# A change to a kernel

A Trainium2 kernel in Tile. Each change is traced through the code before it is run; then its result is given, and at the end why.

## The inputs

From the reference program:

~~~python
kernel_name = 'mk_recurrent_d1_jaxref_r2_1e5ea2'
~~~

The reference program's inputs, by name, type and shape:

~~~text
L0_attn_x: float32 [16, 1024, 512]
L0_attn_W_el: float32 [512, 24]
L0_attn_b_el: float32 [24]
L0_attn_W_le: float32 [24, 512]
L0_attn_b_le: float32 [512]
L0_ffn_router_w: float32 [8, 512]
L0_ffn_expert_weights: float32 [8, 512, 512]
~~~

## The kernel

This version passes the check below. Parts that the changes do not touch are left out, as marked.

~~~python
import math
from contextlib import ExitStack
import concourse.bass as bass
import concourse.tile as tile
from concourse import mybir
from concourse._compat import with_exitstack
F32 = mybir.dt.float32
BF16 = mybir.dt.bfloat16
U32 = mybir.dt.uint32
U16 = mybir.dt.uint16
I32 = mybir.dt.int32
AF = mybir.ActivationFunctionType
ALU = mybir.AluOpType
AX = mybir.AxisListType
ET = mybir.EngineType
P = 128
PSUM = bass.MemoryType.PSUM
DRAM = bass.MemoryType.DRAM
NPAIR = 28
W0, W1, BIAS, MEAN, SCALE, TOKEN, BITS, META = range(8)
ENTRY = META
IN_RANGE = "worked out on the chip from counts that add up to the number of tokens"
def pairs_of(ne=8):
    near = [(a, (a + d) % ne) for d in range(1, ne // 2) for a in range(ne)]
    return [tuple(sorted(k)) for k in near] + [(a, a + ne // 2) for a in range(ne // 2)]
# ... lines 26 to 39 left out
):
    nc = tc.nc
    E = x.shape[-1]
    H = E // 2
    NE = expert_w.shape[0]
    L = w_lat.shape[2] - NE
    KC = E // P
    TPT = 4
    BLK = TPT * P
    xf = x.rearrange("b s e -> (b s) e")
    of = out.rearrange("b s e -> (b s) e")
    N = xf.shape[0]
    NT = N // P
    NB = N // BLK
    EPS = 1e-5
    X = L + NE
    Q = E // 4
    XQ = X + Q
    WY = 2 * XQ
    C = X
    NREST = NPAIR - 1
    NPURE = NT - NREST
    NITEM = 2 * NREST + NE - 1
    SOON = 80
    PARTS_OF = (30, NPURE - 30)
    assert PARTS_OF[0] <= SOON - NREST
    const = ctx.enter_context(tc.tile_pool(name="const", bufs=1))
    bt = ctx.enter_context(tc.tile_pool(name="bt", bufs=1))
    dram = ctx.enter_context(tc.tile_pool(name="dram", bufs=1, space=DRAM))
    lists = dram.tile([NPAIR * N, ENTRY], I32, name="lists")
    yd = dram.tile([N, E], F32, name="yd")
    ed = dram.tile([NITEM * P, E], F32, name="ed")
    ident = const.tile([P, P], F32, name="ident")
    ident_b = const.tile([P, P], BF16, name="ident_b")
    wle3 = const.tile([96, E], BF16, name="wle3")
    w_sb = const.tile([P, NE, KC, E], F32, name="w_sb")
    small = ctx.enter_context(tc.tile_pool(name="small", bufs=3))
    mid = ctx.enter_context(tc.tile_pool(name="mid", bufs=1))
    p1c = ctx.enter_context(tc.tile_pool(name="p1c", bufs=1))
    ps_g = ctx.enter_context(tc.tile_pool(name="ps_g", bufs=2, space=PSUM))
    own = ctx.enter_context(tc.tile_pool(name="own", bufs=1))
    p1 = ExitStack()
    xin = p1.enter_context(tc.tile_pool(name="xin", bufs=5))
    front = p1.enter_context(tc.tile_pool(name="front", bufs=2))
    work = p1.enter_context(tc.tile_pool(name="work", bufs=2))
    sp = p1.enter_context(tc.tile_pool(name="sp", bufs=1))
    cs = sp.tile([P, X + Q], F32, name="cs")
    cd = sp.tile([P, X + Q], F32, name="cd")
    cm = sp.tile([P, 2, H + X], F32, name="cm")
    negb = p1c.tile([P, L], F32, name="negb")
    tri = p1c.tile([P, P], F32, name="tri")
    tri_b = p1c.tile([P, P], BF16, name="tri_b")
    ones_b = p1c.tile([P, P], BF16, name="ones_b")
    ones_f = p1c.tile([1, P], F32, name="ones_f")
    iota_e = p1c.tile([P, NE], F32, name="iota_e")
    cum = p1c.tile([P, NPAIR], BF16, name="cum")
    tok = p1c.tile([P, NT], I32, name="tok")
    eps = p1c.tile([P, 1], F32, name="eps")
    NR = 8 * NPAIR + NE
    ord_sb = p1c.tile([NPAIR, orders.shape[1]], F32, name="ord_sb")
    upto_o = ord_sb[:, 0:NPAIR]
    at = NPAIR
# ... lines 102 to 106 left out
    row_sb = p1c.tile([P, rows.shape[0]], F32, name="row_sb")
# ... lines 108 to 112 left out
    bit_i = p1c.tile([P, 32], I32, name="bit_i")
    ht_b = p1c.tile([TPT * L, TPT * 12], BF16, name="ht_b")
    def load_block(b: int):
        xt = xin.tile([P, TPT, E], F32, name="xt")
        nc.sync.dma_start(
            out=xt, in_=xf[b * BLK : (b + 1) * BLK, :].rearrange("(p j) e -> p j e", p=P)
        )
        return xt
    bas = w_sb[:, NE - 2, 0:2, :].rearrange("p a (b n) -> p (a b) n", b=2)
    gbas = w_sb[:, NE - 2, 2:4, :].rearrange("p a (b n) -> p (a b) n", b=2)
    wl = w_sb[0:96, NE - 3, 2, :]
    wh = w_sb[0:96, NE - 3, 3, :]
    lat = sp.tile([P, KC, X], F32, name="lat")
    ht = sp.tile([TPT * L, TPT * 12], F32, name="ht")
    scales = (2, 4, 8, 16, 32)
    lx = [math.log(sc) for sc in scales]
    NS, HW = len(scales), 2 * E // P
    head = sp.tile([P, HW], F32, name="head")
# ... lines 131 to 147 left out
    def constants():
        v, g = nc.vector, nc.gpsimd
        ki = sp.tile([P, KC + HW], I32, name="ki")
# ... lines 151 to 153 left out
        st.all = sp.tile([P, P], F32, name="all")
        st.own = sp.tile([P, P], F32, name="own")
# ... lines 156 to 159 left out
        kf = sp.tile([P, KC + HW], F32, name="kf")
        v.tensor_copy(kf, ki)
        st.wide = sp.tile([P, NS - 1, HW], F32, name="wide")
        st.part = sp.tile([P, NS - 1, HW], F32, name="part")
        for i, sc in enumerate(scales[:-1]):
            n = float(sc * sc)
            v.tensor_scalar(st.wide[:, i, :], kf[:, KC:], n, None, ALU.is_lt)
            v.tensor_scalar(st.part[:, i, :], st.wide[:, i, :], 1.0 / n, None, ALU.mult)
        n = float(NS)
        den = n * sum(x_ * x_ for x_ in lx) - sum(lx) ** 2
        st.slope = sp.tile([P, NS], F32, name="slope")
# ... lines 171 to 174 left out
    def arguments():
        v, kf = nc.vector, st.kf
        kr = sp.tile([P, KC], F32, name="kr")
        v.tensor_scalar(kr, kf, -1.0, float(E), ALU.mult, ALU.add)
        ka = sp.tile([P, KC], F32, name="ka")
        v.tensor_tensor(ka, kf, kr, ALU.min)
        v.tensor_scalar(ka, ka, 1.0 / E, 1e-8, ALU.mult, ALU.add)
        st.by1 = sp.tile([P, 2, KC], F32, name="by1")
        st.by0 = sp.tile([P, 2, KC], F32, name="by0")
# ... lines 184 to 188 left out
    def more_constants():
        v, g = nc.vector, nc.gpsimd
        g.iota(tok, pattern=[[BLK, NB], [1, TPT]], base=0, channel_multiplier=TPT)
        g.iota(ti, pattern=[[0, 1]], base=0, channel_multiplier=1)
        g.iota(qi, pattern=[[P, NITEM]], base=0, channel_multiplier=1)
        g.memset(ioff, 0)
        g.memset(ones_b, 1.0)
        g.memset(cum, 0.0)
        g.memset(ones_f, 1.0)
        for e in range(NE):
            g.memset(iota_e[:, e : e + 1], float(e))
    def setup():
        v = nc.vector
        cut = sp.tile([P, NS - 1, HW], F32, name="cut")
        sums = sp.tile([P, NS], F32, name="sums")
        every = head.unsqueeze(1)
        v.tensor_mul(cut, st.part, every.to_broadcast([P, NS - 1, HW]))
        v.tensor_reduce(sums[:, 0 : NS - 1], cut, AX.X, ALU.add)
        v.tensor_reduce(sums[:, NS - 1 :], head, AX.X, ALU.add)
# ... lines 208 to 213 left out
        above = sp.tile([P, NS, HW], F32, name="above")
# ... lines 215 to 219 left out
        cnt = sp.tile([P, NS], F32, name="cnt")
        v.tensor_reduce(cnt, above, AX.X, ALU.add)
        nc.tensor.matmul(pn, st.all, cnt, start=True, stop=True)
        ly = sp.tile([P, NS], F32, name="ly")
        v.tensor_scalar(ly, pn, 1.0, None, ALU.max)
        for py in pys:
            v.memset(py[:, 1, X + H : WY], 0.0)
        nc.scalar.activation(ly, ly, AF.Ln)
        nc.scalar.preload_act_table(AF.Sin)
        dim = sp.tile([P, 1], F32, name="dim")
        v.scalar_tensor_tensor(ly, ly, 1.0, st.slope, ALU.mult, ALU.mult, accum_out=dim)
        v.tensor_scalar(dim, dim, 1.0, 2.0, ALU.max, ALU.min)
        d2 = sp.tile([P, 1], F32, name="d2")
        v.tensor_scalar(d2, dim, 0.2, None, ALU.mult)
        arg = sp.tile([P, 2, KC], F32, name="arg")
        v.tensor_scalar(arg, st.by1, d2, dim, ALU.add, ALU.mult)
        v.tensor_add(arg, arg, st.by0)
        sn = sp.tile([P, 2, KC], F32, name="sn")
        nc.scalar.activation(sn, arg, AF.Sin)
        nc.scalar.preload_act_table_set("natural_log_exp_and_others")
        wp = sp.tile([P, 2, X], F32, name="wp")
        wt = sp.tile([P, KC, X], F32, name="wt")
# ... lines 242 to 244 left out
        gain = sp.tile([P, KC], F32, name="gain")
        v.tensor_mul(gain, sn[:, 0, :], sn[:, 1, :])
        for c in range(KC):
            n_ = Q if c < 2 else H
            v.tensor_scalar(
                gbas[:, c, 0:n_], bas[:, c, 0:n_], gain[:, c : c + 1], None, ALU.mult
# ... lines 251 to 268 left out
        spread(1)
        nc.scalar.copy(cs[:, X:], pys[0][:, 0, 0:Q])
        nc.scalar.copy(cd[:, X:], pys[0][:, 1, 0:Q])
        v.tensor_scalar(cs[:, L:X], wt[:, 0, L:], 0.25, None, ALU.mult)
        v.tensor_scalar(cd[:, L:X], wt[:, 1, L:], 0.25, None, ALU.mult)
        v.tensor_scalar(cm[:, :, H + L :], wt[:, 2:4, L:], 0.5, None, ALU.mult)
        spread(2)
        nc.scalar.copy(cm[:, :, 0:H], pys[1][:, :, 0:H])
        transpose(0)
        pw = ps_g.tile([P, 512], F32, name="pg")[:, 0 : KC * L].rearrange(
# ... lines 279 to 291 left out
        begin()
        nc.scalar.copy(cs[:, 0:L], pw[:, 0, :])
        nc.scalar.copy(cd[:, 0:L], pw[:, 1, :])
        nc.scalar.copy(cm[:, :, H : H + L], pw[:, 2:4, :])
        middle()
        transpose(1)
# ... lines 298 to 302 left out
    def setup_code():
        v = nc.vector
        term = sp.tile([96, E], BF16, name="term")
        def kept(k):
            r = slice(32 * k, 32 * k + 32)
            v.tensor_copy(
                by_turns(wle3[r, 0:H]), term[r, 0:H].rearrange("p (a q c) -> p a q c", a=2, c=C)
            )
            v.tensor_copy(wle3[r, H:E], term[r, H:E])
# ... lines 312 to 337 left out
    GT = 2 * TPT
    NG = NT // GT
    AHEAD_S, AHEAD_L = 11, 17
    PBUFS = AHEAD_S + 1
    RT = 2 * GT
    rounds = [(t, RT) for t in range(0, NT, RT)]
    xts = {}
    ps_t = p1.enter_context(tc.tile_pool(name="ps_t", bufs=2, space=PSUM))
    ps_y = p1.enter_context(tc.tile_pool(name="ps_y", bufs=2, space=PSUM))
    pys = [ps_y.tile([P, 2, 512], F32, name=f"py{i}", bufs=1) for i in range(2)]
    recs = [p1c.tile([P, 2 * GT, META], F32, name=f"rec{i}") for i in range(4)]
    rev = p1c.tile([P, NE], F32, name="rev")
    base_b = p1c.tile([1, NPAIR], BF16, name="base_b")
    ti = mid.tile([P, 1], I32, name="ti")
    tf = mid.tile([P, 1], F32, name="tf")
    qi = mid.tile([P, NITEM], I32, name="qi")
# ... lines 354 to 360 left out
    def total(g: int):
        k, j = groups[g // GT], g % GT
        if j == 0:
            k.sum = small.tile([P, GT], F32, name="sum")
            k.sq2 = small.tile([P, GT], F32, name="sq2")
        xr = xts[g // TPT][:, g % TPT, :]
        ps[g] = front.tile([P, H], F32, name="pp", bufs=PBUFS)
# ... lines 368 to 375 left out
    def level():
        while means:
            k, js = means.pop()
            nc.scalar.activation(k.rec[:, js, MEAN], k.sum[:, js], AF.Copy, scale=-4.0 / E)
    def spread(g: int):
        k, j = groups[g // GT], g % GT
        no = work.tile([P, E], BF16, name="no", bufs=2)
        nc.scalar.activation(
            no, xts[g // TPT][:, g % TPT, :], AF.Square, bias=k.sum[:, j : j + 1],
            scale=-float(E), accum_out=k.sq2[:, j : j + 1],
        )
    def scale(s: int, js=slice(0, 8)):
# ... lines 388 to 391 left out
        def made(name):
            return small.tile([P, GT], F32, name=name, bufs=2)[:, js]
        def a():
            o.ln = made("ln")
            nc.scalar.activation(o.ln, k.sq2[:, js], AF.Ln, bias=eps, scale=per)
            o.v = made("ln_v")
            nc.vector.tensor_scalar(o.v, k.sq2[:, js], -0.5 * per, -0.5 * EPS, ALU.mult, ALU.add)
        def b():
            nc.scalar.activation(o.ln, o.ln, AF.Exp, scale=-0.5)
            o.sq = made("ln_sq")
            nc.scalar.activation(o.sq, o.ln, AF.Square)
        def c():
            nc.vector.tensor_mul(o.v, o.sq, o.v)
            nc.vector.scalar_tensor_tensor(r, o.v, 1.5, o.ln, ALU.add, ALU.mult)
        return [a, b, c]
    def fold(g: int):
        k, j = groups[g // GT], g % GT
        xr = xts[g // TPT][:, g % TPT, :]
        p = ps.pop(g)
        sd = front.tile([P, H], F32, name="sd")
        nc.vector.scalar_tensor_tensor(
            sd[:, 0:Q], p[:, 0:Q], k.rec[:, j, MEAN : MEAN + 1], p[:, Q:H], ALU.add, ALU.add
        )
        nc.vector.tensor_sub(sd[:, Q:H], p[:, 0:Q], p[:, Q:H])
        m = front.tile([P, H], F32, name="mm")
        nc.vector.tensor_sub(m, xr[:, 0:H], xr[:, H:E])
        pms[g] = sd, m
    def transpose(g: int):
        pm = pms.pop(g)
        pt = ps_t.tile([P, KC, P], F32, name="pt")
        for c in range(KC):
            nc.tensor.transpose(pt[:, c, :], pm[c // 2][:, c % 2 * P : (c % 2 + 1) * P], ident)
        pmts[g] = front.tile([P, KC, P], F32, name="pmt", bufs=2)
        nc.scalar.copy(pmts[g], pt)
    def by_turns(a):
        return a.rearrange("p (q a c) -> p a q c", a=2, c=C)
    def y_room(g: int):
        b = g // TPT
        if g % TPT == 0:
            ybs[b] = work.tile([P, TPT, 2, WY], F32, name="yb", bufs=2)
        return ybs[b][:, g % TPT, :]
# ... lines 433 to 435 left out
        py = pys[g % 2]
# ... lines 437 to 451 left out
    def store(b: int):
        nc.sync.dma_start(
            out=yd[b * BLK : (b + 1) * BLK, :].rearrange("(p j) n -> p j n", p=P),
            in_=ybs[b].rearrange("p j h n -> p j (h n)")[:, :, 2 * X : 2 * X + E],
        )
    def take_ex(b: int, first: int = 0, past: int = TPT):
        s, a = b * TPT // GT, b * TPT % GT
        k = groups[s]
        if s % 2:
            k.ex = groups[s - 1].wide[:, GT:]
        elif a + first == 0:
            k.wide = small.tile([P, 2 * GT, X], F32, name="ex", bufs=2)
            k.ex = k.wide[:, 0:GT]
        to = k.ex[:, a + first : a + past]
        y = ybs[b][:, first:past]
        nc.vector.tensor_add(to, y[:, :, 0, 0:X], y[:, :, 0, X : 2 * X])
        nc.vector.tensor_add(to, to, y[:, :, 1, H : H + X])
    def code(s: int):
        k = groups[s]
        def bits():
            k.bits = small.tile([P, GT, L], BF16, name="bits", bufs=2)
            nc.vector.tensor_tensor(
                k.bits, k.ex[:, :, 0:L], negb.unsqueeze(1).to_broadcast([P, GT, L]), ALU.is_gt
            )
        def turn_bits(h):
            if h == 0:
                k.bt = small.tile([TPT * L, GT // TPT, P], BF16, name="bt", bufs=2)
            pg = ps_g.tile([P, 512], F32, name="pg")[0 : TPT * L, 0:P]
            nc.tensor.matmul(
                pg, k.bits[:, h : h + TPT, :].rearrange("p j l -> p (j l)"), ident_b, start=True, stop=True
            )
            nc.scalar.copy(k.bt[:, h // TPT, :], pg)
        def syndrome():
            pg = ps_g.tile([P, 512], F32, name="pg")[:, 0 : GT * 12]
            k.pg = pg.rearrange("p (j n) -> p j n", n=12)
            for h in range(GT // TPT):
                nc.tensor.matmul(
                    pg[:, h * TPT * 12 : (h + 1) * TPT * 12], k.bt[:, h, :], ht_b,
                    start=True, stop=True,
                )
        def correct():
            syn = small.tile([P, GT, 12], F32, name="syn")
            nc.vector.tensor_scalar(syn, k.pg, 0.5, None, ALU.is_gt)
            w = small.tile([P, GT], F32, name="w")
            nc.vector.tensor_reduce(w, syn, AX.X, ALU.add)
            fix = small.tile([P, GT, 12], BF16, name="fix")
# ... lines 498 to 503 left out
            worth = small.tile([P, GT, L], F32, name="worth", bufs=1)
# ... lines 505 to 518 left out
    def route(n: int):
        t0, S = rounds[n]
        SN = [P, S, NE]
        st = Group()
        def new(name, shape, dt=F32):
            full = [P, {S: 2 * GT}.get(shape[1], shape[1])] + list(shape[2:])
            made = small.tile(full, dt, name=name, bufs=4 if name == "dst" else 1)
            return made[:, 0 : shape[1]]
        def wide(a):
            return a.unsqueeze(2).to_broadcast(SN)
        rv = rev.unsqueeze(1).to_broadcast(SN)
        v = nc.vector
        def begin():
            s, j = t0 // GT, t0 % GT
            st.ex = groups[s].wide[:, j : j + S]
            st.rec = recs[(t0 // (2 * GT)) % 4][:, t0 % (2 * GT) : t0 % (2 * GT) + S, :]
            st.mx = st.m1 = new("mx", [P, S])
            v.tensor_reduce(st.mx, st.ex[:, :, L:X], AX.X, ALU.max)
            v.tensor_copy(st.rec.bitcast(I32)[:, :, TOKEN], tok[:, t0 : t0 + S])
        def shift():
            st.pb = new("pb", SN)
            v.tensor_tensor(st.pb, st.ex[:, :, L:X], wide(st.mx), ALU.subtract)
            nc.scalar.activation(st.pb, st.pb, AF.Exp)
        def total():
            st.sm = new("sm", [P, S])
            st.den = new("den", [P, S])
            st.ch = small.tile([P, 2, S], F32, name="ch", bufs=1)
            st.wt = small.tile([P, 2, S], F32, name="wt2", bufs=1)
            v.tensor_reduce(st.sm, st.pb, AX.X, ALU.add)
        def largest(src, hot):
            def b():
                st.eq = new("eq", SN)
                v.tensor_tensor(st.eq, src(), wide(st.mx), ALU.is_equal)
            def d():
                st.at = new("at" + hot, [P, S])
                setattr(st, "at" + hot, st.at)
                v.tensor_reduce(st.at, st.eq, AX.X, ALU.max)
            def e():
                setattr(st, hot, new(hot, SN))
                v.tensor_tensor(getattr(st, hot), rv, wide(st.at), ALU.is_equal)
            return [b, lambda: v.tensor_mul(st.eq, st.eq, rv), d, e]
        def rest():
            st.pr = new("pr", SN)
            v.scalar_tensor_tensor(
                st.pr, st.hot1, -1e30, st.ex[:, :, L:X], ALU.mult, ALU.add
            )
        def second():
            st.mx = new("m", [P, S])
            v.tensor_reduce(st.mx, st.pr, AX.X, ALU.max)
        ops = [begin, shift]
        ops += largest(lambda: st.ex[:, :, L:X], "hot1")
        ops += [rest, second] + largest(lambda: st.pr, "hot2")
        def chosen():
            st.sel = new("sel", [P, S, NE + NE // 2], BF16)
            v.tensor_add(st.sel[:, :, 0:NE], st.hot1, st.hot2)
            v.tensor_copy(st.sel[:, :, NE:], st.sel[:, :, 0 : NE // 2])
        def behind():
            st.p2 = new("p2", [P, S])
            v.tensor_tensor(st.p2, st.mx, st.m1, ALU.subtract)
            nc.scalar.activation(st.p2, st.p2, AF.Exp)
# ... lines 579 to 588 left out
        def pair(d, at):
            if d == 1:
                st.oh = new("oh", [P, S, NPAIR], BF16)
            n = min(NE, NPAIR - at)
            v.tensor_mul(
                st.oh[:, :, at : at + n], st.sel[:, :, 0:n], st.sel[:, :, d : d + n]
            )
        for d in range(1, NE // 2 + 1):
            ops.append(lambda d=d: pair(d, (d - 1) * NE))
        A = S // 4
        def quads():
            st.q4 = small.tile([P, 4, NPAIR], BF16, name="q4", bufs=1)[:, 0:A]
            o4 = st.oh.rearrange("p (a b) k -> p a b k", b=4)
            two = small.tile([P, 4, 2, NPAIR], BF16, name="q2", bufs=1)[:, 0:A]
            v.tensor_add(two, o4[:, :, 0:2, :], o4[:, :, 2:4, :])
            v.tensor_add(st.q4, two[:, :, 0, :], two[:, :, 1, :])
        def rank():
            pr = ps_g.tile([P, 512], F32, name="pg")[:, 0 : S * NPAIR]
# ... lines 607 to 635 left out
        def place():
            st.pl = new("pl", [P, S, NPAIR])
            v.tensor_mul(st.pl, st.pk, st.oh)
        def where():
            st.dst = new("dst", [P, S], I32)
            with nc.allow_low_precision("whole numbers"):
                v.tensor_reduce(st.dst, st.pl, AX.X, ALU.add)
        def scatter(j):
            assert groups[(t0 + j) // GT].packed
            dma = nc.gpsimd.indirect_dma_start(
                out=lists,
                out_offset=bass.IndirectOffsetOnAxis(ap=st.dst[:, j : j + 1], axis=0),
                in_=st.rec.bitcast(I32)[:, j, 0:ENTRY],
                in_offset=None,
                bounds_check=NPAIR * N - 1,
                oob_is_err=False,
            )
            tc.declare_no_dep(dma.ins, group="lists", reason="rows of their own")
            tc.add_to_no_dep_group("lists", dma.ins)
        def more():
            st.mo = small.tile([P, NPAIR], F32, name="mo", bufs=1)
            v.tensor_reduce(st.mo, st.q4.rearrange("p a k -> p k a"), AX.X, ALU.add)
        def weigh():
            v.tensor_mul(st.wt, st.ch, st.den.unsqueeze(1).to_broadcast([P, 2, S]))
        def biases():
            v.tensor_mul(st.ch, st.ch, st.wt)
        def swap():
            st.lo = new("lo", [P, S])
            v.tensor_tensor(st.lo, st.athot1, st.athot2, ALU.is_gt)
            v.tensor_sub(st.den, st.wt[:, 0, :], st.wt[:, 1, :])
# ... lines 666 to 679 left out
    def load_expert(e: int):
        nc.sync.dma_start(
            out=w_sb[:, e, :, :], in_=expert_w[e].rearrange("(c p) o -> p c o", p=P)
        )
    qf = bt.tile([P, NITEM], F32, name="qf")
    toks = [bt.tile([P, n], I32, name=f"toks{i}") for i, n in enumerate(PARTS_OF)]
    masks = [bt.tile([P, n], I32, name=f"masks{i}") for i, n in enumerate(PARTS_OF)]
    stats = [bt.tile([P, TOKEN, n], F32, name=f"stats{i}") for i, n in enumerate(PARTS_OF)]
    woff = [bt.tile([1, 2 * P], I32, name=f"woff{i}") for i in range(2)]
    qc = bt.tile([P, NITEM], F32, name="qc")
    ioff = bt.tile([1, 64], I32, name="ioff")
    row_r = bt.tile([P, NR], F32, name="row_r")
    adr_i = bt.tile([P, NITEM], I32, name="adr_i")
    adr_r = bt.tile([P, 3, NREST], I32, name="adr_r")
    md = Group()
    MAGIC = 12582912.0
    def floors(to, src, shift):
        nc.vector.tensor_scalar(to, src, shift, 1.0 / P, ALU.add, ALU.mult)
        nc.vector.tensor_scalar(to, to, MAGIC, -MAGIC, ALU.add, ALU.add)
    def whole_ops(part: int):
        k = Group()
        n = PARTS_OF[part]
        due = 0
        def lengths():
            nonlocal due
            due = thrown[0] + len(scatters)
            k.pc = ps_g.tile([P, 512], F32, name="pg")[0:NPAIR, 0:P]
            nc.tensor.matmul(k.pc, cum, ones_b, start=True, stop=True)
        def full():
            md.full = mid.tile([NPAIR, P], F32, name="full", bufs=2)
            floors(md.full, k.pc, 0.5 - P / 2)
            md.cnt = mid.tile([NPAIR, P], F32, name="cntk")
            nc.vector.tensor_copy(md.cnt, k.pc)
        def rows_():
            k.po = ps_g.tile([P, 512], F32, name="pg")[:, 0 : 2 * NPAIR]
            nc.tensor.matmul(k.po, md.full, whole_o[:, 0, :], start=True, stop=False)
            if part:
                nc.tensor.matmul(k.po, md.h, whole_o[:, 1, :], start=False, stop=False)
            nc.tensor.matmul(k.po, ones_f, whole_o[0:1, 2, :], start=False, stop=True)
        def where():
            start = mid.tile([P, 2 * NPAIR], F32, name="starts")
            nc.vector.tensor_copy(start, k.po)
            scr = mid.tile([P, NPAIR], F32, name="scr")
            k.at = mid.tile([P, 3], F32, name="at3")
            for i, st_ in enumerate((start[:, NPAIR:], steplo_r, stephi_r)):
                nc.vector.scalar_tensor_tensor(
                    scr, start[:, 0:NPAIR], tf, st_, ALU.is_le, ALU.mult,
                    accum_out=k.at[:, i : i + 1],
                )
            k.idx = mid.tile([P, 1], I32, name="idx")
            nc.vector.tensor_add(k.idx, k.at[:, 0:1], tf)
        def experts():
            k.pi = ps_g.tile([P, 512], F32, name="pg")[0:1, 0 : 2 * P]
            for h in range(2):
                nc.tensor.matmul(
                    k.pi[:, h * P : (h + 1) * P], k.at[:, 1 + h : 2 + h], ident,
                    start=True, stop=True,
                )
        def fetch():
            if thrown[0] < due:
                return False
            nc.vector.tensor_copy(woff[part], k.pi)
            k.tt = mid.tile([P, P, ENTRY], I32, name="tt")
            nc.gpsimd.indirect_dma_start(
# ... lines 744 to 750 left out
        def apart():
            k.tf = mid.tile([P, ENTRY, P], F32, name="ttf")
            nc.vector.tensor_copy(
                k.tf[0:n, 0:TOKEN, :],
                k.tt.bitcast(F32)[0:n, :, 0:TOKEN].rearrange("t c o -> t o c"),
            )
            nc.vector.tensor_copy(
                k.tf[0:n, TOKEN:, :], k.tt[0:n, :, TOKEN:].rearrange("t c o -> t o c")
            )
        def turned():
            k.pt = ps_g.tile([P, 512], F32, name="pg")[:, 0 : ENTRY * n].rearrange(
                "p (o t) -> p o t", o=ENTRY
            )
            for o in range(ENTRY):
                nc.tensor.transpose(k.pt[:, o, :], k.tf[0:n, o, :], ident[0:n, 0:n])
        def kept():
            nc.vector.tensor_copy(toks[part], k.pt[:, TOKEN, :])
            nc.vector.tensor_copy(masks[part], k.pt[:, BITS, :])
            nc.vector.tensor_copy(stats[part], k.pt[:, 0:TOKEN, :])
            nc.vector.tensor_scalar(
                stats[part][:, MEAN, :], stats[part][:, MEAN, :], -0.25, None, ALU.mult
            )
            ready.add(("whole", part))
        def upto():
            k.ph = ps_g.tile([P, 512], F32, name="pg")[0:NPAIR, 0:P]
            nc.tensor.matmul(k.ph, upto_o, md.full, start=True, stop=True)
        def bounded():
            if part == 0:
                md.h = mid.tile([NPAIR, P], F32, name="h")
                nc.vector.tensor_scalar(md.h, k.ph, float(n), None, ALU.min)
            else:
                more = mid.tile([NPAIR, P], F32, name="more")
                nc.vector.tensor_sub(more, k.ph, md.h)
                nc.vector.scalar_tensor_tensor(
                    md.h, more, float(n), md.h, ALU.min, ALU.add
                )
        aside.extend([None, lengths, None, full, None, rows_, None, where, upto, None, bounded])
        aside.extend([experts, None, fetch, None, None, apart, None, turned, None, kept])
    ready = set()
    def rest_b():
        pl = md.pl = ps_g.tile([P, 512], F32, name="pg")[0:NE, 0:P]
        nc.tensor.matmul(pl, len_o[:, 0:NE], md.cnt, start=True, stop=False)
        nc.tensor.matmul(pl, len_o[:, NE:], md.h, start=False, stop=True)
    def rest_c():
        md.c = mid.tile([NE, P], F32, name="c")
        floors(md.c, md.pl, P / 2 - 0.5)
    def rest_d():
        pr = md.pr = ps_g.tile([P, 512], F32, name="pg")[:, 0:NR]
        nc.tensor.matmul(pr, md.cnt, rows_o[:, 0, :], start=True, stop=False)
        nc.tensor.matmul(pr, md.h, rows_o[:, 1, :], start=False, stop=False)
        nc.tensor.matmul(pr, md.c, rows_o[0:NE, 2, :], start=False, stop=False)
        nc.tensor.matmul(pr, ones_f, rows_o[0:1, 3, :], start=False, stop=True)
    def rest_e():
        nc.vector.tensor_copy(row_r, md.pr)
    SEG = NE * (NE - 1)
# ... lines 806 to 809 left out
    GI = 8
    def item_ends(room):
        starts = first_i.rearrange("p (e k) -> p e k", e=NE)[:, :, 0]
        end = mid.tile([P, NE], F32, name="end")
# ... lines 814 to 822 left out
        nc.vector.tensor_mul(cmp, cmp, end.unsqueeze(1).to_broadcast([P, NITEM, NE]))
        nc.vector.tensor_reduce(qc, cmp, AX.X, ALU.max)
        nc.vector.scalar_tensor_tensor(qc, qc, -1.0, qf, ALU.add, ALU.min)
    def item_adr(j: int, room):
        n = min(GI, NITEM - j)
        cmp = room[:, 0 : n * SEG].rearrange("p (g k) -> p g k", k=SEG)
        jump = room[:, GI * SEG : GI * SEG + n]
# ... lines 830 to 839 left out
    def item_experts(room):
        cmp = room[0:1, 0 : NITEM * (NE - 1)].rearrange("p (g k) -> p g k", k=NE - 1)
        starts = first_i.rearrange("p (e k) -> p e k", e=NE)[0:1, 1:, 0]
        nc.vector.tensor_tensor(
            cmp,
            qf[0:1, :].unsqueeze(2).to_broadcast([1, NITEM, NE - 1]),
            starts.unsqueeze(1).to_broadcast([1, NITEM, NE - 1]),
            ALU.is_ge,
        )
        with nc.allow_low_precision("whole numbers"):
            nc.vector.tensor_reduce(ioff[:, 0:NITEM], cmp, AX.X, ALU.add)
        ready.add("experts")
    def rest_adr(i: int, room, first, past):
        n = past - first
        cmp = room[:, 0 : n * NPAIR].rearrange("p (g k) -> p g k", k=NPAIR)
        jump = room[:, GI * SEG : GI * SEG + n]
        q = qf[:, first:past]
        nc.vector.tensor_tensor(
            cmp,
            q.unsqueeze(2).to_broadcast([P, n, NPAIR]),
            first_r.unsqueeze(1).to_broadcast([P, n, NPAIR]),
            ALU.is_ge,
        )
        step = row_r[:, (1 + i) * NPAIR : (2 + i) * NPAIR]
        nc.vector.tensor_mul(cmp, cmp, step.unsqueeze(1).to_broadcast([P, n, NPAIR]))
        nc.vector.tensor_reduce(jump, cmp, AX.X, ALU.add)
        nc.vector.tensor_add(adr_r[:, i, first:past], jump, q)
        ready.add(("rest", i, first > 0))
    routes, now, aside, thrown = [], [], [], [0]
    lead = Group()
    def lead_x():
        assert ("whole", 0) in ready
        lead.x = own.tile([P, E], F32, name="x0")
        gather(lead.x, xf, toks[0][:, 0:1], N)
    def lead_normal():
        lead.xn = work.tile([P, E], F32, name="xn0", bufs=1)
        nc.vector.tensor_scalar(
            lead.xn, lead.x, stats[0][:, MEAN, 0:1], stats[0][:, SCALE, 0:1], ALU.subtract, ALU.mult
        )
    def lead_turn():
        pt = ps_t.tile([P, KC, P], F32, name="pt")
        for c in range(KC):
            nc.tensor.transpose(pt[:, c, :], lead.xn[:, c * P : (c + 1) * P], ident)
        lead.xt = own.tile([P, KC, P], F32, name="xt0")
        nc.scalar.copy(lead.xt, pt)
    def gather(dst, src, idx, limit):
        nc.gpsimd.indirect_dma_start(
            out=dst,
            out_offset=None,
            in_=src,
            in_offset=bass.IndirectOffsetOnAxis(ap=idx, axis=0),
            bounds_check=limit - 1,
            oob_is_err=False,
        )
    def push(queue, n=99):
        for _ in range(n):
            if not queue or queue[0] is None:
                break
            if queue[0]() is False:
                return
            queue.pop(0)
        if queue and queue[0] is None:
            queue.pop(0)
    def throw(n):
        for _ in range(min(n, len(scatters))):
            scatters.pop(0)()
            thrown[0] += 1
    def pass_1():
        scales = []
        def steps(ops, n):
            for _ in range(min(n, len(ops))):
                ops.pop(0)()
        nc.scalar.preload_act_table_set("natural_log_exp_and_others")
        loads()
        constants()
        more_constants()
        setup()
        rest = setup_code()
        totals, spreads = list(range(6, NT)), list(range(6, NT))
        for g in range(-2, NT):
            if (g + AHEAD_L) % TPT == 0 and 4 <= (g + AHEAD_L) // TPT < NB:
                xts[(g + AHEAD_L) // TPT] = load_block((g + AHEAD_L) // TPT)
            if g >= 4 and g % TPT == 2 and g // TPT <= NE:
                load_expert(g // TPT - 1)
            if g % TPT == 1 and g > 1:
                take_ex(g // TPT - 1)
            if g < 0:
                continue
            if g + 2 < NT:
                fold(g + 2)
            level()
            steps(scales, 1)
            while totals and totals[0] <= g + AHEAD_S + 1 and totals[0] <= 2 * g + GT:
                total(totals.pop(0))
            while spreads and spreads[0] <= g + AHEAD_S and spreads[0] <= 2 * g + GT - 1:
                spread(spreads[0])
                s, j = divmod(spreads.pop(0), GT)
                if j == GT - 1:
                    scales += scale(s, slice(TPT, GT)) if s == 0 else scale(s)
            if 1 < g + 1 < NT:
                transpose(g + 1)
            steps(rest, 2)
            if g == NT - 1:
                lead_turn()
            filt(g)
            if g % GT == 1 and g > 1:
                now.extend(code(g // GT - 1))
            for n, (t, size) in enumerate(rounds):
                if g == t + size + 1:
                    routes.extend(route(n))
                    if t + size == SOON:
                        routes.append(lambda: whole_ops(0))
            if g < NT - TPT:
                throw(1)
            if now:
                now.pop(0)()
            push(routes, 4)
            push(aside)
            if g == NT - 12:
                lead_x()
            if g == NT - 4:
                lead_normal()
        assert not scales
        take_ex(NB - 1)
    with tc.manual_schedule():
        pass_1()
    p1.close()
    AHEAD_K, AHEAD_X, AHEAD_P, AHEAD_Y, AHEAD_N, AHEAD_T = 10, 7, 4, 5, 5, 3
    BEHIND = 3
    xgp = ctx.enter_context(tc.tile_pool(name="xgp", bufs=14))
    w1 = ctx.enter_context(tc.tile_pool(name="w1", bufs=4))
    w2 = ctx.enter_context(tc.tile_pool(name="w2", bufs=3))
    ps_x = ctx.enter_context(tc.tile_pool(name="ps_x", bufs=1, space=PSUM))
    ps_e = ctx.enter_context(tc.tile_pool(name="ps_e", bufs=4, space=PSUM))
    ps_c = ctx.enter_context(tc.tile_pool(name="ps_c", bufs=1, space=PSUM))
    room = w2.tile([P, 512], F32, name="part0", bufs=2)
    pcs = ps_c.tile([96, 4, P], F32, name="pc")
    class Tile:
        def __init__(self, kind: str, n: int):
            self.kind, self.n = kind, n
    def fetch_tok(k):
        if k.kind == "whole":
            part = int(k.n >= PARTS_OF[0])
            assert ("whole", part) in ready
            t = k.n - part * PARTS_OF[0]
            k.tok = toks[part][:, t : t + 1]
            k.bits = masks[part][:, t : t + 1]
            k.w0, k.w1, k.bias, k.mean, k.scale = (
                stats[part][:, i, t : t + 1] for i in range(TOKEN)
            )
            return
        if k.kind == "item":
            entry = w2.tile([P, ENTRY], I32, name="entry", bufs=16)
            assert ("item", k.n // GI * GI) in ready
            adr = adr_i[:, k.n : k.n + 1]
        else:
            assert ("rest", 0, k.n >= half) in ready
            entry = w2.tile([P, ENTRY], I32, name="rentry", bufs=NREST)
            adr = adr_r[:, 0, k.n : k.n + 1]
        gather(entry, lists, adr, NPAIR * N)
        k.tok, k.bits = (entry[:, i : i + 1] for i in (TOKEN, BITS))
        k.w0, k.w1, k.bias, k.low, k.scale = (
            entry.bitcast(F32)[:, i : i + 1] for i in range(TOKEN)
        )
    def fetch_x(k):
        if k is tiles[0]:
            k.x = lead.x
            return
        k.x = xgp.tile([P, E], F32, name="xg")
        gather(k.x, xf, k.tok, N)
    def fetch_y(k):
        if k.kind == "item":
            return
        k.row = w2.tile([P, E], F32, name="yg", bufs=8)
        gather(k.row, yd, k.tok, N)
    def fetch_parts(k):
        if k.kind == "rest":
            k.parts = []
            for h in range(2):
                assert "stored" in ready and ("rest", 1 + h, k.n >= half) in ready
                part = w2.tile([P, E], F32, name=f"part{h}", bufs=2)
                gather(part, ed, adr_r[:, 1 + h, k.n : k.n + 1], NITEM * P)
                k.parts.append(part)
    def normalize(k):
        if k.kind == "rest" or k is tiles[0]:
            return
        k.xn = w1.tile([P, E], F32, name="xn2", bufs=3)
        if k.kind == "item":
            k.mean = w2.tile([P, 1], F32, name="mean1", bufs=2)
            nc.vector.tensor_scalar(k.mean, k.low, -0.25, None, ALU.mult)
        nc.vector.tensor_scalar(k.xn, k.x, k.mean, k.scale, ALU.subtract, ALU.mult)
    def turn(k):
        if k is tiles[0]:
            k.xt = lead.xt
        if k.kind == "rest" or k is tiles[0]:
            return
        pt = ps_x.tile([P, KC * P], F32, name="pt2")
        for c in range(KC):
            nc.tensor.transpose(pt[:, c * P : (c + 1) * P], k.xn[:, c * P : (c + 1) * P], ident)
        k.xt = w1.tile([P, KC, P], F32, name="xt2", bufs=3)
        nc.scalar.copy(k.xt.rearrange("p c t -> p (c t)"), pt)
    def halves(k):
        k.pl = w1.tile([P, 2 * E], U16, name="pl", bufs=2)
        nc.scalar.copy(
            k.pl.rearrange("p (h e) -> p h e", h=2),
            k.xn.bitcast(U16).rearrange("p (e h) -> p h e", h=2),
        )
        k.plt = w1.tile([P, 2 * KC, P], U16, name="plt", bufs=3)
        nc.sync.dma_start_transpose(out=k.plt, in_=k.pl)
    def joined(k):
        k.xt = w1.tile([P, KC, P], F32, name="xt2", bufs=3)
        nc.scalar.copy(
            k.xt.bitcast(U16).rearrange("p c (t h) -> p h c t", h=2),
            k.plt.rearrange("p (h c) t -> p h c t", h=2),
        )
    regs = {}
    def load_regs(src, i: int):
        _, vals = nc.values_load_multi_w_load_instructions(
            src[0:1, i : i + 4],
            engines=(ET.PE,),
            min_val=0,
            max_val=NE - 1,
            skip_runtime_bounds_check_because=IN_RANGE,
        )
        for n in range(4):
            regs[id(src), i + n] = vals[n]
    def expert(k, h: int):
        if k.kind == "whole":
            part = int(k.n >= PARTS_OF[0])
            src, i = woff[part], h * P + k.n - part * PARTS_OF[0]
        else:
            assert "experts" in ready
            src, i = ioff, k.n
        if (id(src), i) not in regs:
            load_regs(src, i)
        return regs.pop((id(src), i))
    def product(k, h: int):
        pe = ps_e.tile([P, E], F32, name="pe")
        e = expert(k, h)
        for c in range(KC):
            nc.tensor.matmul(
                pe.unsqueeze(1),
                k.xt[:, c, :],
                w_sb[:, bass.ds(e, 1), c, :],
                start=(c == 0),
                stop=(c == KC - 1),
            )
        return pe
    def triple(k):
        if k.kind == "item":
            return
        k.b3 = w2.tile([P, 3, 32], BF16, name="b3", bufs=3)
        some = w2.tile([P, 32], I32, name="some", bufs=2)
        nc.vector.tensor_tensor(some, k.bits.to_broadcast([P, 32]), bit_i, ALU.bitwise_and)
        nc.vector.tensor_tensor(
            k.b3,
            some.unsqueeze(1).to_broadcast([P, 3, 32]),
            bit_i.unsqueeze(1).to_broadcast([P, 3, 32]),
            ALU.is_equal,
        )
    def turn_code(k):
        if k.kind == "item":
            return
        pc = pcs[:, k.at % 4, :]
        nc.tensor.matmul(
            pc, k.b3.rearrange("p k l -> p (k l)"), ident_b, start=True, stop=True
        )
        k.ct = w2.tile([96, P], BF16, name="ct", bufs=4)
        nc.scalar.copy(k.ct, pc)
    def mend(k):
        if k.kind == "item":
            return
        pool, name = (ps_e, "pe") if routes or aside else (ps_g, "pg")
        pw = k.pw = pool.tile([P, E], F32, name=name)
        nc.tensor.matmul(pw, k.ct, wle3, start=True, stop=True)
    def spread_out(k):
        if k.kind == "item":
            return
        nc.vector.tensor_add(k.row, k.pw, k.row)
        k.mix = w2.tile([P, E], F32, name="mix", bufs=3)
        sd, m = by_turns(k.row[:, 0:H]), k.row[:, H:E]
        mix = k.mix[:, 0:H].rearrange("p (a q c) -> p a q c", a=2, c=C)
        nc.vector.tensor_add(mix[:, 0], sd[:, 0], sd[:, 1])
        nc.vector.tensor_sub(mix[:, 1], sd[:, 0], sd[:, 1])
        nc.vector.tensor_sub(k.mix[:, H:E], k.mix[:, 0:H], m)
        nc.vector.tensor_add(k.mix[:, 0:H], k.mix[:, 0:H], m)
    def scaled(out, src, k):
        nc.scalar.activation(out, src, AF.Copy, scale=k.w0)
    def parts_of(k):
        return (slice(0, H), slice(H, E)) if k is tiles[-1] else (slice(0, E),)
    def added(k, src):
        for c in parts_of(k):
            nc.vector.scalar_tensor_tensor(
                k.acc[:, c], src[:, c], k.w1, k.acc[:, c], ALU.mult, ALU.add
            )
            nc.scalar.activation(k.acc[:, c], k.acc[:, c], AF.Silu, bias=k.bias)
    def work_on(k, beside):
        if k.kind == "item":
            pe = product(k, 0)
            beside()
            res = w2.tile([P, E], F32, name="res", bufs=2)
            nc.scalar.copy(res, pe)
            nc.sync.dma_start(out=ed[k.n * P : (k.n + 1) * P, :], in_=res)
            if k.n == NITEM - 1:
                ready.add("stored")
            return
        k.acc = w1.tile([P, E], F32, name="acc", bufs=3)
        if k.kind == "whole":
            pe = product(k, 0)
            scaled(k.acc, pe, k)
            beside()
            added(k, product(k, 1))
        else:
            beside()
            scaled(k.acc, k.parts[0], k)
            added(k, k.parts[1])
    def combine(k):
        if k.kind == "item":
            return
        for c in parts_of(k):
            nc.vector.tensor_mul(k.mix[:, c], k.mix[:, c], k.acc[:, c])
            nc.vector.tensor_add(k.x[:, c], k.mix[:, c], k.x[:, c])
    def put(k):
        if k.kind == "item":
            return
        dma = nc.gpsimd.indirect_dma_start(
            out=of,
            out_offset=bass.IndirectOffsetOnAxis(ap=k.tok, axis=0),
            in_=k.x,
            in_offset=None,
            bounds_check=N - 1,
            oob_is_err=False,
        )
        tc.declare_no_dep(dma.ins, group="rows", reason="rows of their own")
        tc.add_to_no_dep_group("rows", dma.ins)
    LEAD, PAUSE, AMONG = 28, 5, 0
    TAIL = NPURE - LEAD - PAUSE - AMONG
    kinds = ["whole"] * LEAD
    def mixed(kind, n, among):
        for j in range(n):
            yield kind
            yield from ["whole"] * ((j + 1) * among // n - j * among // n)
    kinds += mixed("item", NITEM, AMONG)
    kinds += ["whole"] * PAUSE
    kinds += mixed("rest", NREST, TAIL)
    seen = {}
    tiles = []
    for kind in kinds:
        tiles.append(Tile(kind, seen.get(kind, 0)))
        tiles[-1].at = len(tiles)
        seen[kind] = tiles[-1].n + 1
    assert seen == {"whole": NPURE, "item": NITEM, "rest": NREST}
    half = NREST // 2
    now += code(NG - 1)
    routes += route(len(rounds) - 1) + [lambda: whole_ops(1)] + [None] * 6
    for op in (rest_b, rest_c, rest_d, rest_e):
        routes += [op, None]
    for op in (
        [lambda: item_ends(room), lambda: item_adr(0, room), lambda: item_experts(room)]
        + [lambda j=j: item_adr(j, room) for j in range(GI, NITEM, GI)]
        + [
            lambda i=i, a=a, b=b: rest_adr(i, room, a, b)
            for i in range(3)
            for a, b in ((0, half), (half, NREST))
        ]
    ):
        routes += [op, None]
    NTILE = len(tiles)
    def each(n, op):
        if 0 <= n < NTILE:
            op(tiles[n])
    late = [1 + k // 2 for k in range(NTILE)]
    crossed = [k >= 6 and t.kind != "rest" for k, t in enumerate(tiles)]
    rests = [t for t in tiles if t.kind == "rest"]
    early = {LEAD + NITEM * j // NREST: t for j, t in enumerate(rests)}
    due = {
        "turn": [
            None if crossed[k] else max(k - AHEAD_T, min(k - 2, 3)) for k in range(NTILE)
        ],
        "halves": [k - 4 if crossed[k] else None for k in range(NTILE)],
        "joined": [k - 2 if crossed[k] else None for k in range(NTILE)],
        "triple": [max(k - 3, late[k]) for k in range(NTILE)],
        "turn_code": [max(k - 2, late[k]) for k in range(NTILE)],
        "mend": [max(k - 1, late[k]) for k in range(NTILE)],
    }
    due["spread_out"] = [max(k, m + 1) for k, m in enumerate(due["mend"])]
    due["combine"] = [max(k + 1, m) for k, m in enumerate(due["spread_out"])]
    def those(n, name, op):
        k = range(max(0, n - 2), min(NTILE, n + 5))
        for i in k:
            if due[name][i] == n:
                op(tiles[i])
    with tc.manual_schedule():
        gone = 0
        for n in range(-AHEAD_K, NTILE + 2):
            if n in early:
                fetch_tok(early[n])
            each(n + AHEAD_K, lambda k: k.kind != "rest" and fetch_tok(k))
            each(n + AHEAD_X, fetch_x)
            each(n + AHEAD_P, fetch_parts)
            if n == 0:
                for i in range(AHEAD_Y):
                    each(i, fetch_y)
            if n >= 0:
                each(n + AHEAD_Y, fetch_y)
            each(n + AHEAD_N, normalize)
            those(n, "triple", triple)
            those(n, "spread_out", spread_out)
            those(n, "combine", combine)
            while gone < min(n - BEHIND if n < NTILE - 1 else n, NTILE):
                put(tiles[gone])
                gone += 1
            def beside():
                those(n, "turn", turn)
                those(n, "turn_code", turn_code)
                those(n, "mend", mend)
                those(n, "joined", joined)
                those(n, "halves", halves)
            if 0 <= n < NTILE:
                work_on(tiles[n], beside)
            else:
                beside()
            if n >= 0:
                throw(3)
                if now:
                    now.pop(0)()
                push(routes, 10)
                push(aside)
def kernel(
    L0_attn_x,
    L0_attn_W_el,
    L0_attn_b_el,
    L0_attn_W_le,
    L0_attn_b_le,
    L0_ffn_router_w,
    L0_ffn_expert_weights,
):
    import numpy as np
    import concourse.bacc as bacc
    from concourse.bass_utils import run_bass_kernel_spmd
    E = L0_attn_x.shape[-1]
    N = L0_attn_x.shape[0] * L0_attn_x.shape[1]
    NE = L0_ffn_expert_weights.shape[0]
    k = np.arange(E)
    turn = 2.0 * np.pi * ((k[:, None] * k[None, :]) % E) / E
    basis = ((np.cos(turn) + np.sin(turn)) / np.sqrt(E)).astype(np.float32)
    basis = np.concatenate([basis[k::n, : E // 2] for k, n in ((0, 4), (2, 4), (1, 2))])
    words = (
        "111011100011 110111000110 101110001101 011100011011 000011111111 111100000000 "
        "000011110000 110011001100 101010101010 010101010101 100110011001 011001100110"
    ).split()
    golay_t = np.zeros((24, 12), np.float32)
    golay_t[:12] = [[float(v) for v in r] for r in words]
    golay_t[12:] = np.eye(12)
    golay_4 = np.zeros((96, 48), np.float32)
    for j in range(4):
        golay_4[24 * j : 24 * j + 24, 12 * j : 12 * j + 12] = golay_t
    square = np.stack([np.eye(P), np.triu(np.ones((P, P)), 1)], axis=1).astype(np.float32)
    w_lat = np.concatenate([np.asarray(L0_attn_W_el), np.asarray(L0_ffn_router_w).T], axis=1)
    w_lat = w_lat.reshape(E // P, P, -1).transpose(1, 0, 2)
    w_le3 = np.zeros((3, 32, E), np.float32)
    w_le3[:, :24] = np.asarray(L0_attn_W_le)
    w_le3[:, 24] = np.asarray(L0_attn_b_le)
    pairs = pairs_of(NE)
    dims = 2 * NPAIR + NE + 1
    unit = np.eye(dims)
    n_, h_, c_, one = unit[:NPAIR], unit[NPAIR : 2 * NPAIR], unit[2 * NPAIR : -1], unit[-1]
    whole = [h_[k] - (h_[k - 1] if k else 0.0) for k in range(NPAIR)]
    left = [n_[k] - P * whole[k] for k in range(NPAIR)]
    row_at = [k * float(N) * one + P * whole[k] for k in range(NPAIR)]
    first = [sum(left[:k], 0.0 * one) for k in range(NPAIR)]
    segs = [
        [pairs.index(tuple(sorted((e, (e + i) % NE)))) for i in range(1, NE)] for e in range(NE)
    ]
    starts = [
        P * sum(c_[:e], 0.0 * one) + sum([left[k] for k in segs[e][:i]], 0.0 * one)
        for e in range(NE)
        for i in range(NE - 1)
    ]
    flat = [k for s in segs for k in s]
    def of_pair(k, e):
        return starts[e * (NE - 1) + segs[e].index(k)]
    def steps(a):
        return [a[i] - (a[i - 1] if i else 0.0) for i in range(len(a))]
    cols = list(first)
    cols += steps([row_at[k] - first[k] for k in range(NPAIR)])
    cols += steps([of_pair(k, pairs[k][0]) - first[k] for k in range(NPAIR)])
    cols += steps([of_pair(k, pairs[k][1]) - first[k] for k in range(NPAIR)])
    cols += starts
    cols += steps([row_at[k] - s for k, s in zip(flat, starts)])
    cols += [sum(left[k] for k in segs[e]) for e in range(NE)]
    cols = np.stack(cols, axis=1)
    lens = np.stack([sum(left[k] for k in segs[e]) for e in range(NE)], axis=1)
    upto = np.triu(np.ones((NPAIR, NPAIR)))
    tall = np.zeros((4, NPAIR, cols.shape[1]))
    tall[0], tall[1] = cols[:NPAIR], cols[NPAIR : 2 * NPAIR]
    tall[2, :NE], tall[3, 0] = cols[2 * NPAIR : -1], cols[-1]
    w_starts = [sum(n_[:k], 0.0 * one) - (h_[k - 1] if k else 0.0) for k in range(NPAIR)]
    w_rows = [k * float(N // P) * one + whole[k] - w_starts[k] for k in range(NPAIR)]
    w_cols = np.stack(w_starts + steps(w_rows), axis=1)
    w_tall = np.zeros((3, NPAIR, 2 * NPAIR))
    w_tall[0], w_tall[1] = w_cols[:NPAIR], w_cols[NPAIR : 2 * NPAIR]
    w_tall[2, 0] = w_cols[-1]
    orders = np.concatenate(
        [upto, *w_tall, lens[:NPAIR], lens[NPAIR : 2 * NPAIR], *tall], axis=1
# ... lines 1345 to 1347 left out
    rows = np.concatenate(
        [
            base,
            *(ends[1:] - ends[:-1]).T,
            np.asarray(L0_attn_b_el),
            [2.0**i if i < len(golay_t) else 0.0 for i in range(32)],
        ]
    )
# ... lines 1356 to 1368 left out
    args = [
        nc.dram_tensor(n, a.shape, mybir.dt.from_np(a.dtype), kind="ExternalInput").ap()
        for n, a in arrays.items()
    ]
    out = nc.dram_tensor("out", L0_attn_x.shape, F32, kind="ExternalOutput").ap()
# ... lines 1374 to 1378 left out
~~~

## The check

Each version is built for the chip and then run in the instruction-level simulator with its race detector on. The run must end, and the outputs must be finite and agree with the reference within bounds. A version can fail by a data race, a semaphore race, a deadlock, NaN or inf, wrong values, a read of memory that it has not written, or a refusal by the build. The simulator fills memory that was never written with NaN and refuses most reads of bytes that still belong to an earlier tile. Tile gives a tile its slot at its first write; tiles of one tag take their slots in the order in which the code first writes them, while other ready work may be reordered; a deadlock over slots is found when the kernel is built. The race detector takes semaphore waits and drains, with what follows from them, as order. Queue order serves between TensorE's matmuls and transposes, except in the row-tile case below; on another engine it does not order a compute instruction's write after an earlier compute instruction's read, whatever the distance. It also counts as data races, when nothing orders them, two engines on one PSUM bank and 32-partition quadrant, reads included; two matmuls from different row tiles of one tiling mode into one bank and quadrant; and two Pool instructions in which different Q7 cores both read or both write the same 16 partitions, the cores being counted from each operand's start partition. A wait on an engine's compute instruction covers its earlier compute instructions. Most reads of SBUF or PSUM bytes last written under another tensor's name are refused, padding included.

## Change 1, to the kernel above

~~~diff
--- before.py
+++ after.py
@@ -964,7 +964,7 @@
     with tc.manual_schedule():
         pass_1()
     p1.close()
-    AHEAD_K, AHEAD_X, AHEAD_P, AHEAD_Y, AHEAD_N, AHEAD_T = 10, 7, 4, 5, 5, 3
+    AHEAD_K, AHEAD_X, AHEAD_P, AHEAD_Y, AHEAD_N, AHEAD_T = 11, 8, 4, 5, 6, 3
     BEHIND = 3
     xgp = ctx.enter_context(tc.tile_pool(name="xgp", bufs=14))
     w1 = ctx.enter_context(tc.tile_pool(name="w1", bufs=4))
@@ -1023,7 +1023,7 @@
     def normalize(k):
         if k.kind == "rest" or k is tiles[0]:
             return
-        k.xn = w1.tile([P, E], F32, name="xn2", bufs=3)
+        k.xn = w1.tile([P, E], F32, name="xn2", bufs=4)
         if k.kind == "item":
             k.mean = w2.tile([P, 1], F32, name="mean1", bufs=2)
             nc.vector.tensor_scalar(k.mean, k.low, -0.25, None, ALU.mult)
@@ -1036,7 +1036,7 @@
         pt = ps_x.tile([P, KC * P], F32, name="pt2")
         for c in range(KC):
             nc.tensor.transpose(pt[:, c * P : (c + 1) * P], k.xn[:, c * P : (c + 1) * P], ident)
-        k.xt = w1.tile([P, KC, P], F32, name="xt2", bufs=3)
+        k.xt = w1.tile([P, KC, P], F32, name="xt2", bufs=4)
         nc.scalar.copy(k.xt.rearrange("p c t -> p (c t)"), pt)
     def halves(k):
         k.pl = w1.tile([P, 2 * E], U16, name="pl", bufs=2)
@@ -1047,7 +1047,7 @@
         k.plt = w1.tile([P, 2 * KC, P], U16, name="plt", bufs=3)
         nc.sync.dma_start_transpose(out=k.plt, in_=k.pl)
     def joined(k):
-        k.xt = w1.tile([P, KC, P], F32, name="xt2", bufs=3)
+        k.xt = w1.tile([P, KC, P], F32, name="xt2", bufs=4)
         nc.scalar.copy(
             k.xt.bitcast(U16).rearrange("p c (t h) -> p h c t", h=2),
             k.plt.rearrange("p (h c) t -> p h c t", h=2),
@@ -1137,8 +1137,8 @@
         if k.kind == "item":
             pe = product(k, 0)
             beside()
-            res = w2.tile([P, E], F32, name="res", bufs=2)
-            nc.scalar.copy(res, pe)
+            res = w2.tile([P, E], F32, name=f"part{k.n % 2}", bufs=2)
+            nc.vector.tensor_copy(res, pe)
             nc.sync.dma_start(out=ed[k.n * P : (k.n + 1) * P, :], in_=res)
             if k.n == NITEM - 1:
                 ready.add("stored")
@@ -1216,16 +1216,16 @@
         "turn": [
             None if crossed[k] else max(k - AHEAD_T, min(k - 2, 3)) for k in range(NTILE)
         ],
-        "halves": [k - 4 if crossed[k] else None for k in range(NTILE)],
-        "joined": [k - 2 if crossed[k] else None for k in range(NTILE)],
-        "triple": [max(k - 3, late[k]) for k in range(NTILE)],
-        "turn_code": [max(k - 2, late[k]) for k in range(NTILE)],
+        "halves": [k - 5 if crossed[k] else None for k in range(NTILE)],
+        "joined": [k - 3 if crossed[k] else None for k in range(NTILE)],
+        "triple": [max(k - 4, late[k] - 1) for k in range(NTILE)],
+        "turn_code": [max(k - 3, late[k] - 1) for k in range(NTILE)],
         "mend": [max(k - 1, late[k]) for k in range(NTILE)],
     }
     due["spread_out"] = [max(k, m + 1) for k, m in enumerate(due["mend"])]
     due["combine"] = [max(k + 1, m) for k, m in enumerate(due["spread_out"])]
     def those(n, name, op):
-        k = range(max(0, n - 2), min(NTILE, n + 5))
+        k = range(max(0, n - 2), min(NTILE, n + 6))
         for i in k:
             if due[name][i] == n:
                 op(tiles[i])
~~~

### Trace

1. The diff, in order.
   - `AHEAD_K` 10→11, `AHEAD_X` 7→8, `AHEAD_N` 5→6: entry gathers, x gathers and normalizing move one trip earlier.
   - Tag `xn2` 3→4 slots. Tag `xt2` 3→4 slots, in both `turn` and `joined`.
   - The item's `res` moves from its own tag (2 slots) to `part0`/`part1` by parity. Its copy moves from ScalarE to VectorE.
   - `halves` k-5, `joined` k-3, `triple` k-4 or `late-1`, `turn_code` k-3 or `late-1`. The window in `those` reaches n+5.

2. Left-out lines: parts of `route` (its op list), `item_ends`, `item_adr`, `whole_ops` and `rank` decide nothing below except the length of one queue (step 4).

3. Sizes. 28 pairs give `NREST` 27 and `NITEM` 54+7 = 61. Items are tiles 28..88, five wholes follow, and rests start at tile 94. The `turned` view `ENTRY * n` within 512 floats fits NT = 128 with parts 30 and 71. E is 512.

4. Does the earlier `fetch_tok` meet its assertion? Tile 28 is item 0 and is now fetched at n = 17, so `ready.add` for item 0 must have run by the push at n = 16. Take w as the trip that runs `lambda: whole_ops(1)`. It also pops the first None, five more Nones take w+1..w+5, `rest_b`..`rest_e` take w+6..w+9, `item_ends` w+10 and `item_adr(0)` w+11. So w must be at most 5. `push(routes, 10)` runs ten ops a trip. The printed part of `route` has 12 ops up to `hot2`, four `pair` ops and about a dozen more, so some 35 to 45 ops in all, which gives w = 3 or 4 and item 0 ready at n = 14 or 15. The exact op list is hidden, but the printed ops leave at least a trip. Later batches of eight come one per trip against eight trips of need.

5. Do the earlier item gathers read `lists` before all scatters? By g = 123 one throw a trip has disposed of about 96. The remaining 32 go at three a trip from n = 0, the last 16 after w or so, ending near n = 11. The gather at n = 17 comes after them in program order, and only scatters are exempted among themselves.

6. `xg`, 14 slots: `fetch_x` writes n+8 before the same trip's `put` of n-4, since `gone < n - BEHIND` gives put(k) at k+4. Live: n-4..n+8, thirteen. An item's entry is gathered at k-11 and last read by `normalize` at k-6, well within 16 `entry` slots. Rest tile 94 is fetched at n = 86, and its entry dates from n = 28.

7. `xn2`: first writes for tiles 1..4 at n = -5..-2. Tile 5 is normalized at n = -1, before `turn(1)` is written in that trip. Is that a slot deadlock? VectorE waits for PE transposes of `xn` 1, and PE needs only `xn` 1 and `pt2` for them, so no cycle. The old code had the same shape (fourth tile at n = -1, three slots).
   - At n = 3, `normalize(9)` has a slot after `turn(5)` at the latest. PE ahead of it needs `product(3, 0)` and, from trip 2, `mend(2)` and `mend(3)`, whose `pe` slots are freed by `spread_out(0)` and `spread_out(1)` at n = 2 at the latest. Those stand before `normalize(9)` on VectorE.
   - From n = 4, tile 10 has a slot once `halves(7)` has run at n = 2.
   
   No cycle is found.

8. `xt2`: tiles 1..5 come from `turn` at -1..3, and tile 6 from `joined` at 3, after `turn(5)` in `beside`. Tile 5 takes tile 1's slot and 6 takes tile 2's, both finished by n = 2. At n = 4 tile 7 takes 3's. Steady state holds n..n+3, which is exactly four, and the overwritten n-1 finished its second product a trip earlier.

9. `plt`: written at k-5, read at k-3; in a trip `joined(n+3)` comes before `halves(n+5)`, so at most three slots are live. `pl` is freed by its own transpose DMA. All transposes are on the sync queue, so one stream remains. The window `range(n-2, n+6)` holds k = n+5, and the latest case, `spread_out` of tile 0 at n = 2, is its lower edge. No due trip is missed.

10. `b3`, three slots: `triple` is max(k-4, k//2): 0,0,1,1,2,2,3,3,4,5. `turn_code` is max(k-3, k//2): 0,0,1,1,2,2,3,4,5,6. At n = 3 tiles 6 and 7 are made with 4 and 5 already consumed; at most two are live. Each `triple` comes no later than its `turn_code`, and `triple` precedes `beside`.

11. `ct`, four slots: `mend` is 1,1,2,2,3,4,5. At n = 1, 0,1,2,3 are live, four. At n = 2, tiles 4 and 5 take the slots of 0 and 1, mended at n = 1. Steady state is three. `pcs` at `k.at % 4` is one bank, with each copy right after its matmul; Tile orders PE against ScalarE there, and the value is in `ct` before four trips pass.

12. `res`: a VectorE fp32 read of PSUM into SBUF is legal; the Trainium skill's PSUM page bars only GpSimd and DMA from PSUM. The copy waits for `product(k, 0)`, whose PE predecessors need no later VectorE work.

13. Does `room`, also `part0`, collide with `res`? `room` is first written by `item_ends` at w+10 and serves sixteen ops to w+25, so n = 28 or 29 for w = 3 or 4. Item 0 at n = 28 takes the other `part0` slot, item 1 uses `part1`, and item 2 at n = 30 comes after `room`'s last read. With w = 5 the last op would follow item 2's write; slot choice would then matter, though item 0's slot could serve. The printed op count does not reach w = 5.

14. Parts for tile 94 are gathered at n = 90, after item 60 at n = 88 sets `"stored"`. The slots come back once the sync DMAs of `res` have read them, and `ed` has tracked writers. Full shape `[P, E]` is rewritten each time.

15. Space: `xn2` and `xt2` add 2 KiB each per partition, and the removed `res` tag frees 4 KiB. Net zero.

16. Weighing: no certain fault appears. The riskiest new access is `res` in `part0` beside `room`, closed by the `routes += [op, None]` pacing that ends `room` before item 2. Next is the `("item", ...)` assertion one trip earlier, with slack of a trip or more on the visible op count. A pass is expected.

Verdict before the run: it passes the check (chance of passing: 85 in 100).

### Result

The version passed the check. It also gave the right result on a Trainium2 chip.

## Why change 1 passed

A near version deadlocked:

~~~text
DeadlockException: Deadlock detected!
Tile xn2_4719 (needed by I-4720, InstTensorScalarPtr from kernel.py::1030) is waiting for a slot of tag 'xn2' (without tag= or offset=, a tile's tag is its name) of pool 'w1' (bufs=3); all of that tag's slots are held by xn2_4670, xn2_4676, xn2_4682.
Tile yg_5000 (needed by I-5003, InstDMACopy from kernel.py::886) is waiting for a slot of tag 'yg' (without tag= or offset=, a tile's tag is its name) of pool 'w2' (bufs=8); all of that tag's slots are held by yg_4695, yg_4699, yg_4703, yg_4707, yg_4711, yg_4715, yg_4809, yg_4894.
If the tiles on a line above must be live at the same time, raise bufs= for their tag or give some of them another tag.
[cut]
~~~

From that version to this one:

~~~diff
--- before.py
+++ after.py
@@ -1024,5 +1024,5 @@
         if k.kind == "rest" or k is tiles[0]:
             return
-        k.xn = w1.tile([P, E], F32, name="xn2", bufs=3)
+        k.xn = w1.tile([P, E], F32, name="xn2", bufs=4)
         if k.kind == "item":
             k.mean = w2.tile([P, 1], F32, name="mean1", bufs=2)
~~~

The tightest place is `normalize` of tile 6 in trip n = 0. `AHEAD_N` = 6 writes tiles 1 to 5 in trips -5 to -1 and tile 6 at n = 0. `turn` is due at -1, 0, 1 for tiles 1, 2, 3.

With `bufs=4`, tile 6 takes tile 2's slot. On TensorE `turn(2)` follows only `product(0, 0)` in that trip, because `beside` runs "turn" before "turn_code". Neither needs later VectorE work.

With `bufs=3`, tile 6 needs tile 3's slot, so it waits for `turn(3)` at n = 1. Ahead of that on TensorE stand `turn_code` of tiles 0 and 1, now due at 0. They read `b3`, which `triple` writes on VectorE behind the waiting `normalize`: a cycle.

The message fits. Six `yg` tiles precede xn2_4719, which are the six `fetch_y` calls of trip 0. So it is likely tile 6, and the three holders likely tiles 3, 4, 5. The `yg_5000` line is likely a consequence: a ninth row, of trip 3, for which none of eight is free.

The kernel before the change survived three slots because tile 6 was normalized at n = 1 and needed `turn(3)` of that same trip. The code gives the queue orders; the message gives the slot rule's effect.

The trace in hindsight. The forecast was right. One sum is loose: in step 4, twelve ops, four `pair` ops and about a dozen more make about 28, and the rest of the 35 to 45 are left-out ops.

Step 7 bears on the real risk but samples tiles 5, 9 and 10. It passes over tile 6 at n = 0, where `triple` stands behind `normalize` and the fourth slot is decisive. Its "No cycle is found" therefore holds without the reason that matters. Step 16 ranks `room` and the `("item", ...)` assertion as riskiest and omits `xn2`.

Step 4 (w = 3 or 4) and step 13 rest on left-out `route` ops, and step 5's throw counts are estimates; step 3 infers NT = 128. The pass settles the assertions, the `room` slot and the scatter order for this version, though not the exact w. The reported chip run gave the right result.

To carry over. When a producer is moved a trip earlier in a manually ordered loop, run the prologue trips tile by tile: for each write, find the reader that frees its slot, and check that nothing ahead of that reader on its engine needs work queued behind the waiting write.
